# A change to a kernel

A Trainium2 kernel in raw Bass. Each change is traced through the code before it is run; then its result is given, and at the end why.

## The inputs

From the reference program:

~~~python
kernel_name = 'mk_conv_preact_d2_conv_nchw256_r2_5adcac'
_drawn_inputs = setup_inputs
def setup_inputs(seed: int=0):
    np.random.seed(seed)
    _w = jnp.asarray
    def _rec_inputs():
        import jax
        import jax.numpy as jnp
        _gk = jax.random.key(seed)
        x = -0.0003929 + 0.9999 * jax.random.normal(jax.random.fold_in(_gk, 1), (16, 128, 32, 32), jnp.float32)
        return x
    x = _rec_inputs()
    def _L0_conv_setup():
        import jax, jax.numpy as jnp
        import numpy as np
        from jax import lax
        BN_EPS = 1e-05
        key = jax.random.key(seed)
        ks = jax.random.split(key, 4)
        B, C1, H, W = (16, 128, 32, 32)
        E, C2, K = (4, 128, 3)
        x = jax.random.normal(ks[0], (B, C1, H, W), dtype=jnp.float32)
        w_route = jax.random.normal(ks[1], (E, C1), dtype=jnp.float32) * 0.02
        b_route = jnp.zeros((E,), dtype=jnp.float32)
        w_experts = jax.random.normal(ks[2], (E, C2, C1, K, K), dtype=jnp.float32) * 0.02
        bn_gamma = jnp.ones((C2,), dtype=jnp.float32)
        bn_beta = jnp.zeros((C2,), dtype=jnp.float32)
        bn_mean = jnp.zeros((C2,), dtype=jnp.float32)
        bn_var = jnp.ones((C2,), dtype=jnp.float32)
        return {'x': x, 'w_route': w_route, 'b_route': b_route, 'w_experts': w_experts, 'bn_gamma': bn_gamma, 'bn_beta': bn_beta, 'bn_mean': bn_mean, 'bn_var': bn_var}
    _L0_conv_all = _L0_conv_setup()
    _L0_conv_in = {k: v for k, v in _L0_conv_all.items() if k in ('w_route', 'b_route', 'w_experts', 'bn_gamma', 'bn_beta', 'bn_mean', 'bn_var')}
    del _L0_conv_all
    def _L1_conv_setup():
        import jax, jax.numpy as jnp
        import numpy as np
        key = jax.random.key(seed)
        kx, kw = jax.random.split(key)
        x = jax.random.normal(kx, (32, 128, 56, 56), dtype=jnp.float32)
        W = jax.random.normal(kw, (128, 128, 3, 3), dtype=jnp.float32)
        return {'x': x, 'W': W}
    _L1_conv_all = _L1_conv_setup()
    _L1_conv_in = {k: v for k, v in _L1_conv_all.items() if k in ('W',)}
    del _L1_conv_all
    return {'x': x, 'L0_conv_w_route': _L0_conv_in['w_route'], 'L0_conv_b_route': _L0_conv_in['b_route'], 'L0_conv_w_experts': _L0_conv_in['w_experts'], 'L0_conv_bn_gamma': _L0_conv_in['bn_gamma'], 'L0_conv_bn_beta': _L0_conv_in['bn_beta'], 'L0_conv_bn_mean': _L0_conv_in['bn_mean'], 'L0_conv_bn_var': _L0_conv_in['bn_var'], 'L1_conv_W': _L1_conv_in['W']}
def setup_inputs(seed=0):
    import zlib
    import numpy as np
    out = dict(_drawn_inputs(seed))
    spreads = {'L0_conv_b_route': (0.0, 0.381),
     'L0_conv_bn_gamma': (1.0, 0.2),
     'L0_conv_bn_beta': (0.0, 0.1),
     'L0_conv_bn_mean': (0.0, 0.1),
     'L0_conv_bn_var': (1.0, 0.2)}
    factors = {'L0_conv_w_route': 52.774}
    for name, (base, spread) in spreads.items():
        noise = np.random.default_rng([zlib.crc32(name.encode()), seed]).standard_normal(out[name].shape)
        drawn = base * np.exp(spread * noise) if base else spread * noise
        out[name] = jnp.asarray(drawn.astype(out[name].dtype))
    for name, factor in factors.items():
        out[name] = (out[name] * factor).astype(out[name].dtype)
    return out
~~~

## The kernel

This version passes the check below. Parts that the changes do not touch are left out, as marked.

~~~python
from contextlib import ExitStack
import numpy as np
import concourse.bass as bass
from concourse import mybir
F32 = mybir.dt.float32
F16 = mybir.dt.float16
I32 = mybir.dt.int32
ALU = mybir.AluOpType
ACT = mybir.ActivationFunctionType
B, C, H, W = 16, 128, 32, 32
E, K = 4, 3
HW = H * W
GSIZE = 4
PH = H + 2
KCO = K * C
BANK = 512
GN_EPS = 1e-5
BN_EPS = 1e-5
ACT_SCALE = 256.0
TILES, TROWS = H // 4, 4
POINTS = 6
M1, M2, P1, P2, P0, PINF = range(POINTS)
INVERSE_SCALE = -1.0 / 6.0
# ... lines 24 to 26 left out
DIRECT_PARTS = ((G1, (1,)), (G1, (0, 2)), (G0, (0, 1, 2)), (G2, (0, 1, 2)))
TAP_ORDER = (4, 3, 5, 1, 0, 2, 7, 6, 8)
MID, IN = 0, 1
LAG = 3
CHAINS = B + LAG
LATE = 1
LAST_TILES = 6
LAST_ROWS = LAST_TILES * TROWS
LAST_REST = H - LAST_ROWS + 1
LAST_SCALE = 64.0
# ... lines 37 to 41 left out
def build(nc, x, w_experts, w_sign, params, out):
    x_v = x.rearrange("b c h w -> b c (h w)")
    out_v = out.rearrange("b c h w -> b c (h w)")
# ... lines 45 to 47 left out
    with ExitStack() as ctx:
        def sb(name, shape, dt=F32):
            return ctx.enter_context(nc.sbuf_tensor(name, shape, dt))
        def psum(name, shape):
            return ctx.enter_context(nc.psum_tensor(name, shape, F32))
        def sem(name):
            return ctx.enter_context(nc.semaphore(name))
        X = sb("X", [C, B * HW])
# ... lines 56 to 62 left out
        V = [sb(f"V{p}", [C, TILES, POINTS, W]) for p in range(2)]
        minus = sb("minus", [C, BANK])
        sums = sb("sums", [C, TILES, 2, W])
        diffs = sb("diffs", [C, TILES, 2, W])
        outer = sb("outer", [C, TILES, 2, W])
        y = [sb(f"y{p}", [C, TILES, TROWS, W]) for p in range(2)]
        hn = sb("hn", [C, HW])
        last_size = LAST_TILES * POINTS * W + LAST_REST * W
        hi = [sb(f"hi{p}", [C, HW if p != (B - 1) % 2 else last_size], F16) for p in range(2)]
        lo = [sb(f"lo{p}", [C, HW if p != (B - 1) % 2 else last_size], F16) for p in range(2)]
        ev = [sb(f"ev{p}", [C, HW]) for p in range(2)]
        ws_raw = sb("ws_raw", [C, K * KCO])
        ws = sb("ws", [C, K * KCO], F16)
        wpoint = sb("wpoint", [C, 4, KCO], F16)
        prm = sb("prm", [C, P_COLS])
        ones = sb("ones", [C, C])
        ones16 = sb("ones16", [C, C], F16)
        gdist = sb("gdist", [C, C], I32)
        gge = sb("gge", [C, C])
        gmat = sb("gmat", [C, C])
# ... lines 83 to 88 stand in the diff
        bn_mscale = sb("bn_mscale", [C, 1])
        bn_shift = sb("bn_shift", [C, 1])
        bn_direct = sb("bn_direct", [C, 1])
        bn_tiles = sb("bn_tiles", [C, 1])
        bshare = sb("bshare", [C, E])
        wroute = sb("wroute", [C, E])
        parts = {i: sb(f"parts{i}", [C, n, 6]) for i, n in ((0, QUARTERS), (1, 2))}
        agg = {i: sb(f"agg{i}", [C, 2]) for i in (0, 1)}
        first_d = sb("first_d", [C, 1])
        first_dev = sb("first_dev", [C, E])
        last_gm = sb("last_gm", [C, 1])
        last_nm = sb("last_nm", [C, 1])
        last_ysum = sb("last_ysum", [C, 1])
        last_var = sb("last_var", [C, 1])
        last_spread = sb("last_spread", [C, 1])
        junk = {n: sb(f"junk_{n}", [C, HW]) for n in ("mean", "var", "mid")}
        warm_out = sb("warm_out", [C, 1])
        stats = sb("stats", [C, CHAINS, 4])
        base = sb("base", [C, 1])
        gdev2 = sb("gdev2", [C, CHAINS, 2])
# ... lines 109 to 113 left out
        ve = sb("ve", [C, CHAINS, 2])
        rstd = sb("rstd", [C, CHAINS, 2])
        nbias = sb("nbias", [C, CHAINS, 2])
        ysum = sb("ysum", [C, B])
        zr = sb("zr", [C, B])
        pooled = sb("pooled", [C, B, E])
        th = sb("th", [C, B, E])
        route = sb("route", [C, B, E])
        pb = psum("pb", [C, TILES, 2, W])
        pa = psum("pa", [C, TILES, 2, W])
        pe_ = psum("pe_", [C, TILES, 2, W])
        pc = psum("pc", [C, 2, BANK])
        pd = psum("pd", [C, 2, BANK])
        ps = psum("ps", [C, BANK])
        x_quarter_loaded = [sem(f"x_quarter_loaded{q}") for q in range(QUARTERS)]
        x_loaded = {i: sem(f"x_loaded{i}") for i in range(1, B)}
        we_loaded = [sem(f"we_loaded{g}") for g in range(K)]
        ws_loaded = sem("ws_loaded")
        prm_loaded = sem("prm_loaded")
        zeroed = sem("zeroed")
# ... lines 134 to 139 stand in the diff
        route_prm_ready = sem("route_prm_ready")
        ws_ready = sem("ws_ready")
        parts_ready = sem("parts_ready")
        agg_ready = sem("agg_ready")
        nm_in_ready = sem("nm_in_ready")
        nm_mid_ready = sem("nm_mid_ready")
        var_in_ready = sem("var_in_ready")
        var_mid_ready = sem("var_mid_ready")
        gnm_ready = sem("gnm_ready")
        base_ready = sem("base_ready")
        gdev2_ready = sem("gdev2_ready")
        less_ready = sem("less_ready")
        dev_ready = sem("dev_ready")
        dev2_ready = sem("dev2_ready")
        spread_ready = sem("spread_ready")
        gvar_ready = sem("gvar_ready")
        ve_ready = sem("ve_ready")
        rstd_ready = sem("rstd_ready")
        nbias_mid_ready = sem("nbias_mid_ready")
# ... lines 159 to 183 left out
        silu_ready = sem("silu_ready")
# ... lines 185 to 194 left out
        last_m_ready = sem("last_m_ready")
# ... lines 196 to 201 left out
        h_ready = sem("h_ready")
# ... lines 203 to 209 left out
        out_ready = sem("out_ready")
        stored = sem("stored")
        ND = 1
        DVE_RESIDUAL = (0, B - 1)
        def img(i):
            return X[:, i * HW:(i + 1) * HW]
        def quarter(q):
            n = HW // QUARTERS
            return img(0)[:, q * n:(q + 1) * n]
# ... lines 219 to 235 left out
        def direct_bank(i):
            return (pc, pd)[i + 2 - ND]
# ... lines 238 to 259 left out
        def h_before(i):
            return sum(1 for j in DVE_RESIDUAL if j < i)
        def wait_h(eng, i):
            if i == B - 1:
                eng.wait_ge(h_ready, h_before(i) + 2)
            elif i in DVE_RESIDUAL:
                eng.wait_ge(h_ready, h_before(i) + 1)
# ... lines 267 to 272 left out
        def plane(part, i):
            return part[i % 2][:, 0:HW].rearrange("p (h w) -> p h w", w=W)
# ... lines 275 to 284 left out
        def reach(k, first, last, size):
            return max(first, 1 - k), min(last, size + 1 - k)
        block = ctx.enter_context(nc.Block())
        @block.sync
        def _(sp):
            def load(i):
                sp.dma_start(img(i), x_v[i, :, :]).then_inc(x_loaded[i], 16)
            def load_row(slot, row):
                sp.dma_start(we[:, :, slot, :], we_v[:, row, :, :]).then_inc(we_loaded[slot], 16)
            for q in (0, 2):
                sp.dma_start(quarter(q), x_quarters[0, q, :, :]).then_inc(x_quarter_loaded[q], 16)
            sp.dma_start(prm[:], params).then_inc(prm_loaded, 16)
            load(1)
            load_row(G1, 1)
            load_row(G0, 0)
            load_row(G2, 2)
            load(2)
            load(3)
            sp.dma_start(ws_raw[:], ws_v).then_inc(ws_loaded, 16)
            for i in range(4, B):
                sp.wait_ge(x_loaded[i - 3], 16)
                load(i)
# ... lines 307 to 318 stand in the diff
        def _(pool):
            g = nc.gpsimd
            def power(c):
                a, b = cols(c)
                if c == 0:
                    pool.wait_ge(first_ve_ready, 1)
                else:
                    pool.wait_ge(ve_ready, c)
                g.tensor_tensor(rstd[:, c, a:b], ve[:, c, a:b], nhalf[:, a:b], ALU.pow).then_inc(rstd_ready, 1)
            def residual(i):
                pool.wait_ge(silu_ready, silus(i))
                g.dma_start(img(i), flat3(y[i % 2][:]), accum_op=ALU.add).then_inc(added[i % 2], 16)
            def add_output(i):
                pool.wait_ge(h_stored[i], 16)
                pool.wait_ge(evacuated, i + 1)
                g.dma_start(out_v[i, :, :], ev[i % 2][:], accum_op=ALU.add).then_inc(out_added[i % 2], 16)
            g.memset(nhalf[:], -0.5).then_inc(zeroed, 1)
            g.memset(ones16[:], 1.0).then_inc(zeroed, 1)
            g.memset(ones[:], 1.0).then_inc(zeroed, 1)
            g.memset(epsilon[:, 0:1], GN_EPS / ACT_SCALE ** 2).then_inc(zeroed, 1)
            g.iota(gdist[:], [[GSIZE, C // GSIZE], [0, GSIZE]], base=0, channel_multiplier=-1) \
             .then_inc(gdist_ready, 1)
# ... lines 341 to 346 stand in the diff
            for c in range(LAG):
                power(c)
            for t in range(ND):
                if t not in DVE_RESIDUAL:
                    residual(t)
            for t in range(1, B + 1):
                power(t + LAG - 1)
                if 0 <= t - 2 < B - LATE:
                    add_output(t - 2)
                if ND <= t < B and t not in DVE_RESIDUAL:
                    residual(t)
        @block.tensor
        def _(pe):
            mm_ = nc.tensor.matmul
            def warm(products):
                for n in range(products):
                    mm_(pd[:, 0, 0:C], ones16[:], ones16[:], start=True, stop=True)
            def first_group_mean():
                pe.wait_ge(agg_ready, 1)
                mm_(gnm(0, IN), gneg[:], agg[0][:, 0:1], start=True, stop=True).then_inc(gnm_ready, 1)
# ... lines 367 to 372 left out
            def group_mean(c):
# ... lines 374 to 379 left out
                mm_(gnm(c, k), gmat[:], nm(c, k), start=True, stop=True).then_inc(gnm_ready, 1)
            def group_var(c):
# ... lines 382 to 387 left out
                mm_(gvar(c, k), gmat[:], data, start=True, stop=True).then_inc(gvar_ready, 1)
            def group_stats(c):
# ... lines 390 to 395 left out
                mm_(gstats(c, 0, 4, step), gmat[:], stats[:, c, 0:4:step], start=True, stop=True).then_inc(gvar_ready, 1)
            def route_logits(i):
                pe.wait_ge(pooled_ready, i + 1)
                mm_(logits(i), ones[:], pooled[:, i, :], start=True, stop=True).then_inc(logits_ready, 1)
            def direct_part(i, part, half, some=slice(None)):
                slot, taps = DIRECT_PARTS[part]
                ky = {G0: 0, G1: 1, G2: 2}[slot]
                last = part == len(DIRECT_PARTS) - 1
# ... lines 404 to 408 left out
                r0, r1 = reach(ky, half * (H // 2), (half + 1) * (H // 2), H)
                rows = direct_bank(i)[:, half, :].rearrange("p (h w) -> p h w", w=W)
                for kx in taps[some]:
                    c0, c1 = reach(kx, 0, W, W)
                    mm = mm_(rows[:, r0 - half * (H // 2):r1 - half * (H // 2), c0:c1],
                             U[i % RING][:, slot, kx * C:(kx + 1) * C],
                             xn[i % RING][:, r0 + ky:r1 + ky, c0 + kx - 1:c1 + kx - 1],
                             start=(part == 0), stop=(last and kx == taps[-1]))
                if last and kx == taps[-1]:
                    mm.then_inc(direct_ready, 1)
            def point(t, bank, j, k, weights):
                for n, kx in enumerate(KX_ORDER):
                    c0, c1 = reach(kx, 0, W, W)
                    mm = mm_(bank[:, :, j, c0:c1], weights[:, kx * C:(kx + 1) * C],
# ... lines 423 to 447 left out
            def product(i, part, tap, first, last):
                ky, kx = tap // K, tap % K
                r0, r1 = reach(ky, first // W, last // W, H)
                c0, c1 = reach(kx, 0, W, W)
                rows = pc[:, first // BANK, 0:last - first].rearrange("p (h w) -> p h w", w=W)
                mm = mm_(rows[:, r0 - first // W:r1 - first // W, c0:c1], ws[:, tap * C:(tap + 1) * C],
                         plane((hi, lo)[part], i)[:, r0 + ky - 1:r1 + ky - 1, c0 + kx - 1:c1 + kx - 1],
                         start=(part == 0 and tap == TAP_ORDER[0]), stop=(part == 1 and tap == TAP_ORDER[-1]))
                if part == 1 and tap == TAP_ORDER[-1]:
                    mm.then_inc(conv_ready, 1)
            def sign_half(i, part, half, taps=TAP_ORDER):
# ... lines 459 to 464 left out
                for tap in taps:
                    product(i, part, tap, half * BANK, (half + 1) * BANK)
            def last_pair(part, n):
                r = rank(B)
                bank, points = ((pb, (M1, M2)), (pa, (P1, P2)), (pe_, (P0, PINF)))[n]
                if part == 0:
                    pe.wait_ge(last_hi_ready, n + 1)
                    if n == 0:
                        pe.wait_ge(sign_points_ready, 4)
                        pe.wait_ge(minus_ready, r)
                    elif n == 1:
                        pe.wait_ge(sums_ready, 2 * r)
                    else:
                        pe.wait_ge(y_ready, 4 * r + 2)
                else:
                    pe.wait_ge(last_lo_ready, n + 1)
                for j, k in enumerate(points):
                    weights = ws[:, (k - P0) * 2 * KCO:((k - P0) * 2 + 1) * KCO] if k >= P0 else wpoint[:, k, :]
                    for m, kx in enumerate(KX_ORDER):
                        c0, c1 = reach(kx, 0, W, W)
                        mm = mm_(bank[:, 0:LAST_TILES, j, c0:c1], weights[:, kx * C:(kx + 1) * C],
                                 last_points((hi, lo)[part])[:, :, k, c0 + kx - 1:c1 + kx - 1],
# ... lines 487 to 497 stand in the diff
                    c0, c1 = reach(kx, 0, W, W)
# ... lines 499 to 513 stand in the diff
            pe.wait_ge(gmat_ready, 2)
            first_group_mean()
            warm(WARM[1])
            group_var(0)
            warm(WARM[2])
            route_logits(0)
            warm(WARM[3])
            group_mean(1)
            warm(WARM[4])
            direct_part(0, 0, 0)
            group_var(1)
            direct_part(0, 0, 1)
            direct_part(0, 1, 0)
            route_logits(1)
            direct_part(0, 1, 1)
            direct_part(0, 2, 0)
            group_mean(2)
            direct_part(0, 2, 1, slice(0, 2))
            group_var(2)
            direct_part(0, 2, 1, slice(2, 3))
            direct_part(0, 3, 0)
            direct_part(0, 3, 1)
            route_logits(2)
            for t in range(1, B + 1):
                c = t + LAG - 1
                if t < B:
                    minus_points(t)
                    if t > 1:
                        group_stats(c)
                    plus_points(t)
                    if t == 1:
                        group_stats(c)
                    end_points(t)
                if t == 1:
                    pe.wait_ge(ws_ready, 1)
                if t == B:
                    sign_conv_last()
                elif t == B - 1:
                    sign_half(t - 1, 0, 0)
                    sign_half(t - 1, 0, 1, TAP_ORDER[:5])
# ... lines 554 to 559 stand in the diff
                else:
                    sign_half(t - 1, 0, 0)
                    sign_half(t - 1, 0, 1)
                    if c < B:
                        route_logits(c)
                    sign_half(t - 1, 1, 0)
                    sign_half(t - 1, 1, 1)
        @block.scalar
        def _(act):
            activation = nc.scalar.activation
            def mean_in(i):
                act.wait_ge(x_loaded[i], 16)
                wait(act, nm_in_ready, i)
                activation(junk["mean"][:], img(i), ACT.Identity, scale=-1.0 / HW,
                           accum_out=nm(i, IN)).then_inc(nm_in_ready, 1)
            def var_in(i):
                act.wait_ge(nm_in_ready, i + 1)
                wait(act, var_in_ready, i)
                activation(junk["var"][:], img(i), ACT.Square, bias=nm(i, IN),
                           accum_out=var[:, i, IN:IN + 1]).then_inc(var_in_ready, 1)
            def mean_mid(i):
                c = i + LAG
                act.wait_ge(silu_ready, silus(i))
                activation(nm(c, MID), ysum[:, i:i + 1], ACT.Identity, bias=nm(i, IN),
                           scale=-1.0 / HW).then_inc(nm_mid_ready, 1)
            def var_mid(i):
# ... lines 586 to 589 left out
                activation(junk["mid"][:], img(i), ACT.Square, bias=nm(c, MID),
                           accum_out=var[:, c, MID:MID + 1]).then_inc(var_mid_ready, 1)
            def last_mean():
                i, c = B - 1, CHAINS - 1
                act.wait_ge(silu_ready, silus(i) - 1)
                activation(last_nm[:], ysum[:, i:i + 1], ACT.Identity, bias=nm(i, IN),
                           scale=-1.0 / HW).then_inc(last_nm_ready, 1)
                act.wait_ge(silu_ready, silus(i))
                act.wait_ge(last_nm_ready, 1)
                activation(nm(c, MID), last_ysum[:], ACT.Identity, bias=last_nm[:, 0:1],
                           scale=-1.0 / HW).then_inc(nm_mid_ready, 1)
            def last_variance():
                i, c = B - 1, CHAINS - 1
                act.wait_ge(nm_mid_ready, i + 1)
                for half in range(2):
                    act.wait_ge(h_ready, h_before(i) + half + 1)
                    wait(act, var_mid_ready, i + half)
                    activation(junk["mid"][:, 0:BANK], img(i)[:, half * BANK:(half + 1) * BANK], ACT.Square,
                               bias=nm(c, MID),
                               accum_out=(var[:, c, MID:MID + 1], last_var[:])[half]).then_inc(var_mid_ready, 1)
                    if half == 0:
# ... lines 611 to 613 left out
                        activation(last_spread[:], dev2[:, c, MID:MID + 1], ACT.Identity, bias=var[:, c, MID:MID + 1],
                                   scale=float(HW)).then_inc(last_spread_ready, 1)
# ... lines 616 to 619 left out
            def squares(c):
# ... lines 621 to 629 left out
                if in_one(c):
                    act.wait_ge(base_ready, 1)
                    activation(dev2[:, c, a:b], stats[:, c, a:b], ACT.Square, bias=base[:, 0:1]).then_inc(dev2_ready, 1)
                else:
                    activation(dev2[:, c, a:b], gnm(c, a), ACT.Square, bias=nm(c, a),
                               scale=-1.0).then_inc(dev2_ready, 1)
            def add_variance(c, k):
# ... lines 637 to 641 left out
                activation(spread(c, k), dev2[:, c, k:k + 1], ACT.Identity, bias=var[:, c, k:k + 1],
                           scale=float(HW)).then_inc(spread_ready, 1)
            def deviation(c):
                if c < B:
                    act.wait_ge(nm_in_ready, c + 1)
                    activation(dev[:, c:c + 1], gnm(c, IN), ACT.Identity, bias=nm(c, IN), scale=-1.0) \
# ... lines 648 to 652 left out
            def variance(c):
                k = cols(c)[0]
                last = c == CHAINS - 1
                act.wait_ge(gvar_ready, c + 1)
                activation(ve[:, c, k:k + 1], gvar(c, k), ACT.Identity, bias=epsilon[:, last:last + 1],
                           scale=1.0 / (HW * (LAST_SCALE if last else ACT_SCALE) ** 2)).then_inc(ve_ready, 1)
            def variances(c):
                a, b = cols(c)
                act.wait_ge(gvar_ready, c + 1)
                activation(gdev2[:, c, a:b], gstats(c, a, b), ACT.Square, bias=base[:, 0:1]).then_inc(gdev2_ready, 1)
                act.wait_ge(gdev2_ready, c - LAG + 1)
                activation(less[:, c, a:b], gdev2[:, c, a:b], ACT.Identity, bias=epsilon[:, 0:1],
                           scale=-1.0 / ACT_SCALE ** 2).then_inc(less_ready, 1)
                act.wait_ge(less_ready, c - LAG + 1)
                for k in range(a, b):
                    op = activation(ve[:, c, k:k + 1], gvar(c, k), ACT.Identity, bias=less[:, c, k:k + 1],
                                    scale=1.0 / (HW * ACT_SCALE ** 2))
                op.then_inc(ve_ready, 1)
            def bias(c, k):
                act.wait_ge(rstd_ready, c + 1)
                activation(nbias[:, c, k:k + 1], gnm(c, k), ACT.Copy,
                           scale=rstd[:, c, k:k + 1]).then_inc((nbias_mid_ready, nbias_in_ready)[k], 1)
            def pooled_plane(i):
                act.wait_ge(dev_ready, i)
                act.wait_ge(rstd_ready, i + 1)
                activation(zr[:, i:i + 1], dev[:, i:i + 1], ACT.Copy, scale=rstd[:, i, IN:IN + 1]) \
                    .then_inc(zr_ready, 1)
            def normalise(i):
# ... lines 681 to 684 left out
                normalise_rows(i, 0, H)
            def normalise_rows(i, first, last):
                act.wait_ge(nbias_in_ready, i + 1)
                activation(xn[i % RING][:, 1 + first:1 + last, :],
                           img(i).rearrange("p (h w) -> p h w", h=H)[:, first:last, :], ACT.Identity,
                           bias=nbias[:, i, IN:IN + 1], scale=rstd[:, i, IN:IN + 1]).then_inc(xn_ready, 1)
            def routing(i):
                act.wait_ge(logits_ready, i + 1)
                activation(th[:, i, :], logits(i), ACT.Tanh, scale=0.5).then_inc(th_ready, 1)
                act.wait_ge(th_ready, i + 1)
                activation(route[:, i, :], th[:, i, :], ACT.Copy, bias=0.5, scale=0.5).then_inc(route_ready, 1)
            def mix(i):
# ... lines 697 to 703 left out
                activation(flat(U[i % RING][:]), flat(we[:, 0, :, :]), ACT.Copy,
                           scale=route[:, i, 0:1]).then_inc(mix_first, 1)
            def mix_first_part(i, part):
                act.wait_ge(route_ready, i + 1)
                act.wait_ge(we_loaded[DIRECT_PARTS[part][0]], 16)
                activation(kernel_part(U[i % RING], part), kernel_part(we[:, 0, :, :], part), ACT.Copy,
                           scale=route[:, i, 0:1]).then_inc(mix_first, 1)
            def sign_weights():
                act.wait_ge(ws_loaded, 16)
                activation(ws[:], ws_raw[:], ACT.Sign).then_inc(ws_ready, 1)
            def copy_minus(t):
# ... lines 715 to 717 left out
                activation(minus[:], flat3(pb[:]), ACT.Copy).then_inc(minus_ready, 1)
            def silu(i):
                if i == 0:
                    act.wait_ge(bn_ready, 5)
                if i < ND:
                    act.wait_ge(direct_ready, 2 * (i + 1))
                    activation(flat3(y[i % 2][:]), flat(direct_bank(i)[:]), ACT.Silu, bias=bn_shift[:, 0:1],
                               scale=bn_direct[:, 0:1], accum_out=ysum[:, i:i + 1]).then_inc(silu_ready, 1)
                elif i < B - 1:
                    act.wait_ge(y_ready, 4 * (rank(i) + 1))
                    activation(flat3(y[i % 2][:]), flat3(y[i % 2][:]), ACT.Silu, bias=bn_shift[:, 0:1],
                               scale=bn_tiles[:, 0:1], accum_out=ysum[:, i:i + 1]).then_inc(silu_ready, 1)
                else:
                    for half in range(2):
                        act.wait_ge(y_ready, 4 * rank(i) + 4 + 2 * half)
                        part = flat3(y[i % 2][:, half * (TILES // 2):(half + 1) * (TILES // 2), :, :])
                        activation(part, part, ACT.Silu, bias=bn_shift[:, 0:1], scale=bn_tiles[:, 0:1],
                                   accum_out=(ysum[:, i:i + 1], last_ysum[:])[half]).then_inc(silu_ready, 1)
            def split_hi(i):
# ... lines 737 to 740 left out
                for first, last in ((0, H // 2 + 1), (H // 2 + 1, H)) if i == 0 else ((0, H),):
                    activation(plane(hi, i)[:, first:last, :], img(i).rearrange("p (h w) -> p h w", h=H)[:, first:last, :],
                               ACT.Identity, bias=nbias[:, c, MID:MID + 1], scale=rstd[:, c, MID:MID + 1]) \
                        .then_inc(hi_ready, 1)
            def split_hn(i):
                c = i + LAG
                wait(act, lo_ready, i)
                activation(hn[:], img(i), ACT.Identity, bias=nbias[:, c, MID:MID + 1],
                           scale=rstd[:, c, MID:MID + 1]).then_inc(hn_ready, 1)
            def last_hi():
                c = CHAINS - 1
                act.wait_ge(rstd_ready, c + 1)
                act.wait_ge(conv_ready, 2 * (B - 2))
                for n, k in enumerate((M1, P1, P0)):
                    act.wait_ge(last_v_ready, (2, 4, 5)[n])
                    activation(last_points(hi)[:, :, k:k + 2, :], V[0][:, 0:LAST_TILES, k:k + 2, :], ACT.Copy,
                               scale=rstd[:, c, MID:MID + 1]).then_inc(last_hi_ready, 1)
                activation(last_rest(hi), xn[1][:, LAST_ROWS:H + 1, :], ACT.Copy,
                           scale=rstd[:, c, MID:MID + 1]).then_inc(last_hi_ready, 1)
            def last_copy_minus():
                act.wait_ge(last_m_ready, 1)
# ... lines 762 to 767 stand in the diff
                    act.wait_ge(out_added[i % 2], 16 * (i // 2))
                activation(ev[i % 2][:], flat(pc[:]), ACT.Copy, scale=1.0 / ACT_SCALE).then_inc(evacuated, 1)
            for q in (1, 3):
                act.dma_start(quarter(q), x_quarters[0, q, :, :]).then_inc(x_quarter_loaded[q], 16)
            act.wait_ge(zeroed, 1)
            activation(warm_out[:], nhalf[:, 0:1], ACT.Silu)
            act.wait_ge(zeroed, 5 + RING)
            bias(0, IN)
            routing(0)
            mix_first_part(0, 0)
            mix_first_part(0, 1)
            deviations(1)
            normalise_rows(0, H // 2 + 1, H)
            mix_first_part(0, 2)
            variance(1)
            bias(1, IN)
            pooled_plane(1)
            normalise(1)
            mix_first_part(0, 3)
# ... lines 787 to 826 left out
                if c < B:
                    normalise(c)
                if t > 1:
                    silu(t)
                if 1 < t < B - 1:
                    mean_mid(t)
                if c + 1 < B:
                    mean_in(c + 1)
                if c < B:
                    routing(c)
                    mix(c)
                if c + 1 < B:
                    var_in(c + 1)
                if c + 1 < CHAINS - 1:
                    squares(c + 1)
                if c + 1 < B:
                    add_variance(c + 1, IN)
            last_mean()
            last_variance()
            variance(CHAINS - 1)
# ... lines 847 to 852 stand in the diff
            def group_matrix():
                dve.wait_ge(gdist_ready, 1)
                v.tensor_scalar(gge[:], gdist[:], -float(GSIZE - 1), 1.0 / GSIZE, ALU.is_ge, ALU.mult) \
                 .then_inc(gge_ready, 1)
                dve.wait_ge(gge_ready, 1)
                v.scalar_tensor_tensor(out=gmat[:], in0=gdist[:], scalar=0.0, in1=gge[:], op0=ALU.is_le,
                                       op1=ALU.mult).then_inc(gmat_ready, 1)
                dve.wait_ge(gmat_ready, 1)
                v.tensor_scalar(gneg[:], gmat[:], -1.0, None, ALU.mult).then_inc(gmat_ready, 1)
            def parameters():
                dve.wait_ge(prm_loaded, 16)
                v.tensor_scalar(bn_ve[:], prm[:, P_VAR:P_VAR + 1], BN_EPS, None, ALU.add).then_inc(bn_ve_ready, 1)
                v.tensor_scalar(bshare[:], prm[:, P_BROUTE:P_BROUTE + E], 1.0 / C, None, ALU.mult) \
                 .then_inc(route_prm_ready, 1)
                v.tensor_scalar(wroute[:], prm[:, P_WROUTE:P_WROUTE + E], -1.0 / ACT_SCALE, None, ALU.mult) \
                 .then_inc(route_prm_ready, 1)
            def bn_factor():
                dve.wait_ge(bn_rs_ready, 1)
                v.tensor_tensor(bn_full[:], bn_rs[:], prm[:, P_GAMMA:P_GAMMA + 1], ALU.mult).then_inc(bn_ready, 1)
            def bn_scales():
# ... lines 873 to 881 left out
            def part_stats(i, n):
                size = HW // parts[i].shape[1]
                v.bn_stats(parts[i][:, n, :], img(i)[:, n * size:(n + 1) * size]).then_inc(parts_ready, 1)
# ... lines 885 to 887 left out
            def columns(i):
                dve.wait_ge(agg_ready, i + 1)
                v.tensor_scalar(nm(i, IN), agg[i][:, 0:1], -1.0, None, ALU.mult).then_inc(nm_in_ready, 1)
                v.tensor_scalar(var[:, i, IN:IN + 1], agg[i][:, 1:2], float(HW), None, ALU.mult) \
# ... lines 892 to 899 left out
            def first_routes():
# ... lines 901 to 903 left out
                v.tensor_scalar(base[:], agg[0][:, 0:1], first_d[:, 0:1], None, ALU.subtract).then_inc(base_ready, 1)
# ... lines 905 to 913 left out
            def top_rows():
                dve.wait_ge(nbias_in_ready, 1)
                dve.wait_ge(zeroed, 4 + RING)
                last = H // 2 + 1
                v.tensor_scalar(xn[0][:, 1:1 + last, :], img(0).rearrange("p (h w) -> p h w", h=H)[:, 0:last, :],
# ... lines 919 to 950 left out
            def kernel_rows(i, sign):
# ... lines 952 to 954 left out
                first = M1 if sign < 0 else P1
                dve.wait_ge(even_ready, 2 * r + 1)
                v.tensor_tensor(um[:, first, :], even[:, 0, :], u[:, G1, :], ALU.subtract if sign < 0 else ALU.add) \
                 .then_inc(kernel_ready, 1)
                dve.wait_ge(even_ready, 2 * r + 2)
                v.scalar_tensor_tensor(out=um[:, first + 1, :], in0=u[:, G1, :], scalar=2.0 * sign,
                                       in1=even[:, 1, :], op0=ALU.mult, op1=ALU.add).then_inc(kernel_ready, 1)
            def all_rows(i):
# ... lines 963 to 965 left out
                v.scalar_tensor_tensor(out=flat3(e_rows[:]), in0=flat(xn[i % RING][:, 0:H, :]), scalar=-4.0,
                                       in1=flat(xn[i % RING][:, 2:2 + H, :]), op0=ALU.mult, op1=ALU.add) \
                 .then_inc(e_ready, 1)
            def inner_rows(i):
                if i < ND or i >= B:
                    return
                rows = lambda first: xn[i % RING][:, first:first + H, :].rearrange("p (t k) w -> p t (k w)", k=TROWS)
# ... lines 973 to 1005 left out
            def inverse_inner(t):
# ... lines 1007 to 1013 left out
                if t >= 2:
                    if t - 2 in DVE_RESIDUAL:
                        dve.wait_ge(h_ready, h_before(t - 2) + 1)
# ... lines 1017 to 1021 left out
            def inverse_outer(t):
# ... lines 1023 to 1025 left out
                for a, b in ((0, TILES // 2), (TILES // 2, TILES)) if t == B - 1 else ((0, TILES),):
                    for k, row, scale in ((0, 0, K_ZERO), (1, 3, K_INF)):
                        v.scalar_tensor_tensor(out=yt[:, a:b, row, :], in0=pe_[:, a:b, k, :], scalar=scale,
                                               in1=outer[:, a:b, k, :], op0=ALU.mult, op1=ALU.add) \
                         .then_inc(y_ready, 1)
            def residual(i):
                dve.wait_ge(silu_ready, silus(i))
                v.tensor_tensor(img(i), flat3(y[i % 2][:]), img(i), ALU.add).then_inc(h_ready, 1)
            def residual_last():
                i = B - 1
                for half in range(2):
                    dve.wait_ge(silu_ready, silus(i) - 1 + half)
                    part = img(i)[:, half * BANK:(half + 1) * BANK]
                    rows = flat3(y[i % 2][:, half * (TILES // 2):(half + 1) * (TILES // 2), :, :])
                    v.tensor_tensor(part, rows, part, ALU.add).then_inc(h_ready, 1)
            def low_part(i):
                dve.wait_ge(hn_ready, i + 1)
                dve.wait_ge(hi_ready, his(i))
                if i >= 2:
                    dve.wait_ge(conv_ready, 2 * (i - 1))
                v.tensor_tensor(lo[i % 2][:, 0:HW], hn[:], hi[i % 2][:, 0:HW], ALU.subtract).then_inc(lo_ready, 1)
            def sign_points():
                dve.wait_ge(ws_ready, 1)
                dve.wait_ge(conv_ready, 2 * (B - 2))
                g = lambda row: ws[:, row * KCO:(row + 1) * KCO]
                even_s = lo[(B - 1) % 2][:, 0:2 * KCO].rearrange("p (k n) -> p k n", k=2)
                v.tensor_tensor(even_s[:, 0, :], g(0), g(2), ALU.add).then_inc(sign_even_ready, 1)
                v.scalar_tensor_tensor(out=even_s[:, 1, :], in0=g(2), scalar=4.0, in1=g(0), op0=ALU.mult,
                                       op1=ALU.add).then_inc(sign_even_ready, 1)
                dve.wait_ge(sign_even_ready, 2)
                for k, op, scale in ((M1, ALU.subtract, -2.0), (P1, ALU.add, 2.0)):
# ... lines 1057 to 1062 stand in the diff
                v.tensor_scalar(last_gm[:], gnm(c, MID), 1.0, None, ALU.mult).then_inc(last_gm_ready, 1)
                dve.wait_ge(last_gm_ready, 1)
                dve.wait_ge(h_ready, h_before(i) + 2)
                v.tensor_scalar(xn[1][:, 1:1 + H, :], img(i).rearrange("p (h w) -> p h w", h=H), last_gm[:, 0:1], None,
                                ALU.add).then_inc(centred, 1)
            def last_rows_of_points():
                dve.wait_ge(centred, 1)
                n = LAST_ROWS
                v.scalar_tensor_tensor(out=flat3(e_rows[:, 0:LAST_TILES]), in0=flat(xn[1][:, 0:n, :]), scalar=-4.0,
                                       in1=flat(xn[1][:, 2:2 + n, :]), op0=ALU.mult, op1=ALU.add) \
                 .then_inc(last_e_ready, 1)
                rows = lambda first: xn[1][:, first:first + n, :].rearrange("p (t k) w -> p t (k w)", k=TROWS)
                v.tensor_tensor(f_rows[:, 0:LAST_TILES].rearrange("p t k w -> p t (k w)"), rows(2)[:, :, W:3 * W],
                                rows(0)[:, :, W:3 * W], ALU.subtract).then_inc(last_f_ready, 1)
            def last_transform():
                er, fr, vi = e_rows[:, 0:LAST_TILES], f_rows[:, 0:LAST_TILES], V[0][:, 0:LAST_TILES]
                dve.wait_ge(last_e_ready, 1)
                dve.wait_ge(last_f_ready, 1)
                for k, op, scale in ((M1, ALU.subtract, -2.0), (P1, ALU.add, 2.0)):
                    v.tensor_tensor(vi[:, :, k, :], er[:, :, 2, :], er[:, :, 1, :], op).then_inc(last_v_ready, 1)
                    v.scalar_tensor_tensor(out=vi[:, :, k + 1, :], in0=fr[:, :, 0, :], scalar=scale,
# ... lines 1084 to 1087 left out
            def last_low_parts():
# ... lines 1089 to 1098 left out
                v.scalar_tensor_tensor(out=last_rest(lo), in0=xn[1][:, LAST_ROWS:H + 1, :],
                                       scalar=rstd[:, c, MID:MID + 1], in1=last_rest(hi), op0=ALU.mult,
                                       op1=ALU.subtract).then_inc(last_lo_ready, 1)
            def last_inverse():
                n, scale = LAST_TILES * 2 * W, INVERSE_SCALE / LAST_SCALE
                dve.wait_ge(last_minus_ready, 1)
                dve.wait_ge(last_m_ready, 2)
                v.tensor_tensor(flat3(sums[:])[:, 0:n], flat3(pa[:])[:, 0:n], minus[:, 0:n], ALU.add) \
                 .then_inc(last_sums_ready, 1)
                v.tensor_tensor(flat3(diffs[:])[:, 0:n], flat3(pa[:])[:, 0:n], minus[:, 0:n], ALU.subtract) \
                 .then_inc(last_sums_ready, 1)
                sm, df, yt = sums[:, 0:LAST_TILES], diffs[:, 0:LAST_TILES], y[0][:, 0:LAST_TILES]
                wait_h(dve, B - 2)
                dve.wait_ge(last_sums_ready, 1)
                v.tensor_tensor(yt[:, :, 2, :], sm[:, :, 0, :], sm[:, :, 1, :], ALU.subtract) \
                 .then_inc(last_rows_ready, 1)
                v.scalar_tensor_tensor(out=yt[:, :, 0, :], in0=sm[:, :, 1, :], scalar=-0.25, in1=sm[:, :, 0, :],
                                       op0=ALU.mult, op1=ALU.add).then_inc(last_rows_ready, 1)
                dve.wait_ge(last_sums_ready, 2)
                v.scalar_tensor_tensor(out=yt[:, :, 1, :], in0=df[:, :, 1, :], scalar=-0.5, in1=df[:, :, 0, :],
                                       op0=ALU.mult, op1=ALU.add).then_inc(last_rows_ready, 1)
                v.scalar_tensor_tensor(out=yt[:, :, 3, :], in0=df[:, :, 1, :], scalar=-2.0, in1=df[:, :, 0, :],
                                       op0=ALU.mult, op1=ALU.add).then_inc(last_rows_ready, 1)
                dve.wait_ge(last_rows_ready, 4)
                part = img(B - 1)[:, 0:LAST_ROWS * W]
                v.scalar_tensor_tensor(out=part, in0=flat3(yt), scalar=scale, in1=part, op0=ALU.mult, op1=ALU.add) \
# ... lines 1125 to 1141 stand in the diff
                part_stats(0, q)
            aggregate(0)
            parameters()
            columns(0)
            first_spread()
            first_routes()
            first_variance()
            dve.wait_ge(x_loaded[1], 16)
            part_stats(1, 0)
            first_pooled()
            part_stats(1, 1)
            top_rows()
            aggregate(1)
            columns(1)
            for part in range(2):
                for x in (1, 2, 3):
                    mix_part(part, x)
            mix_part(2, 1)
            pool_routes(1)
            mix_part(2, 2)
# ... lines 1162 to 1211 left out
def kernel(x, L0_conv_w_route, L0_conv_b_route, L0_conv_w_experts, L0_conv_bn_gamma, L0_conv_bn_beta,
# ... lines 1213 to 1226 left out
    out = nc.dram_tensor("out", (B, C, H, W), F32, kind="ExternalOutput").ap()
# ... lines 1228 to 1230 left out
~~~

## The check

Each version is built for the chip and then run in the instruction-level simulator with its race detector on. The run must end, and the outputs must be finite and agree with the reference within bounds. A version can fail by a data race, a semaphore race, a deadlock, NaN or inf, wrong values, a read of memory that it has not written, or a refusal by the build. The simulator fills memory that was never written with NaN and refuses most reads of bytes that still belong to an earlier tile.

## Change 1, to the kernel above

~~~diff
--- before.py
+++ after.py
@@ -83,6 +83,8 @@
         gneg = sb("gneg", [C, C])
         nhalf = sb("nhalf", [C, 2])
         epsilon = sb("epsilon", [C, 2])
+        eye = gge
+        last_out = ws_raw[:, 0:HW - LAST_ROWS * W]
         bn_ve = sb("bn_ve", [C, 1])
         bn_rs = sb("bn_rs", [C, 1])
         bn_full = sb("bn_full", [C, 1])
@@ -134,6 +136,8 @@
         gdist_ready = sem("gdist_ready")
         gge_ready = sem("gge_ready")
         gmat_ready = sem("gmat_ready")
+        eye_ready = sem("eye_ready")
+        last_out_ready = sem("last_out_ready")
         bn_ve_ready = sem("bn_ve_ready")
         bn_rs_ready = sem("bn_rs_ready")
         bn_ready = sem("bn_ready")
@@ -307,12 +311,9 @@
             for i in range(B - LATE):
                 wait_h(sp, i)
                 sp.dma_start(out_v[i, :, :], img(i)).then_inc(h_stored[i], 16)
-            done = 0
-            for first, last, ready in ((0, LAST_ROWS * W, 2), (LAST_ROWS * W, HW, 3)):
-                done += 1
-                sp.wait_ge(out_ready, ready)
-                sp.dma_start(out_v[B - 1, :, first:last], img(B - 1)[:, first:last]).then_inc(stored, 16)
-            sp.wait_ge(stored, 16 * done)
+            sp.wait_ge(out_ready, 2)
+            sp.dma_start(out_v[B - 1, :, 0:LAST_ROWS * W], img(B - 1)[:, 0:LAST_ROWS * W]).then_inc(stored, 16)
+            sp.wait_ge(stored, 32)
             for p in range(2):
                 sp.wait_ge(out_added[p], 16 * ((B - LATE + 1 - p) // 2))
         @block.gpsimd
@@ -341,6 +342,8 @@
             for p in range(RING):
                 g.memset(xn[p][:, 0:PH:PH - 1, :], 0.0).then_inc(zeroed, 1)
             g.memset(epsilon[:, 1:2], GN_EPS / LAST_SCALE ** 2).then_inc(zeroed, 1)
+            pool.wait_ge(gmat_ready, 1)
+            g.iota(gdist[:], [[1, C]], base=0, channel_multiplier=-1).then_inc(gdist_ready, 1)
             pool.wait_ge(zeroed, 1)
             pool.wait_ge(bn_ve_ready, 1)
             g.tensor_tensor(bn_rs[:], bn_ve[:], nhalf[:, 0:1], ALU.pow).then_inc(bn_rs_ready, 1)
@@ -487,11 +490,14 @@
                                  start=(part == j == m == 0), stop=(part == j == 1 and m == K - 1))
                 if part == 1:
                     mm.then_inc(last_m_ready, 1)
+            def last_residual():
+                pe.wait_ge(silu_ready, 1)
+                pe.wait_ge(eye_ready, 1)
+                pe.wait_ge(h_ready, h_before(B - 1) + 2)
+                mm_(pd[:, 0, 0:(H - LAST_ROWS) * W], eye[:], img(B - 1)[:, LAST_ROWS * W:HW], start=True, stop=False)
             def last_direct(part):
                 (pe.wait_ge(last_hi_ready, 4) if part == 0 else pe.wait_ge(last_lo_ready, 4))
                 rows = pd[:, 0, 0:(H - LAST_ROWS) * W].rearrange("p (h w) -> p h w", w=W)
-                if part == 0:
-                    pe.wait_ge(silu_ready, 1)
                 for tap in TAP_ORDER:
                     ky, kx = tap // K, tap % K
                     r0, r1 = reach(ky, LAST_ROWS, H, H)
@@ -499,15 +505,17 @@
                     first = r0 + ky - 1 - (LAST_ROWS - 1)
                     mm = mm_(rows[:, r0 - LAST_ROWS:r1 - LAST_ROWS, c0:c1], ws[:, tap * C:(tap + 1) * C],
                              last_rest((hi, lo)[part])[:, first:first + r1 - r0, c0 + kx - 1:c1 + kx - 1],
-                             start=(part == 0 and tap == TAP_ORDER[0]), stop=(part == 1 and tap == TAP_ORDER[-1]))
+                             start=False, stop=(part == 1 and tap == TAP_ORDER[-1]))
                 if part == 1:
                     mm.then_inc(last_m_ready, 1)
             def sign_conv_last():
-                for n in range(3):
+                for n in range(2):
                     last_pair(0, n)
                     last_pair(1, n)
                 last_direct(0)
                 last_direct(1)
+                last_pair(0, 2)
+                last_pair(1, 2)
             pe.wait_ge(zeroed, 2)
             warm(WARM[0])
             pe.wait_ge(zeroed, 3)
@@ -554,6 +562,7 @@
                     group_mean(c + 1)
                     sign_half(t - 1, 0, 1, TAP_ORDER[5:])
                     sign_half(t - 1, 1, 0, TAP_ORDER[:5])
+                    last_residual()
                     group_var(c + 1)
                     sign_half(t - 1, 1, 0, TAP_ORDER[5:])
                     sign_half(t - 1, 1, 1)
@@ -762,6 +771,12 @@
                 act.wait_ge(sums_ready, 2 * rank(B))
                 activation(minus[:, 0:LAST_TILES * 2 * W], flat3(pb[:])[:, 0:LAST_TILES * 2 * W],
                            ACT.Copy).then_inc(last_minus_ready, 1)
+            def last_direct_out():
+                act.wait_ge(last_m_ready, 3)
+                activation(last_out, pd[:, 0, 0:(H - LAST_ROWS) * W], ACT.Copy,
+                           scale=1.0 / LAST_SCALE).then_inc(last_out_ready, 1)
+                act.wait_ge(last_out_ready, 1)
+                act.dma_start(out_v[B - 1, :, LAST_ROWS * W:HW], last_out).then_inc(stored, 16)
             def evacuate(i):
                 act.wait_ge(conv_ready, 2 * (i + 1))
                 if i >= 2:
@@ -847,6 +862,7 @@
             last_hi()
             evacuate(B - 2)
             last_copy_minus()
+            last_direct_out()
         @block.vector
         def _(dve):
             v = nc.vector
@@ -1057,6 +1073,9 @@
                     v.tensor_tensor(wpoint[:, k, :], even_s[:, 0, :], g(1), op).then_inc(sign_points_ready, 1)
                     v.scalar_tensor_tensor(out=wpoint[:, k + 1, :], in0=g(1), scalar=scale, in1=even_s[:, 1, :],
                                            op0=ALU.mult, op1=ALU.add).then_inc(sign_points_ready, 1)
+                dve.wait_ge(gdist_ready, 2)
+                dve.wait_ge(gmat_ready, 2)
+                v.tensor_scalar(eye[:], gdist[:], 0.0, LAST_SCALE, ALU.is_equal, ALU.mult).then_inc(eye_ready, 1)
             def centre_last():
                 i, c = B - 1, CHAINS - 1
                 dve.wait_ge(gnm_ready, gnm_chain(c))
@@ -1125,17 +1144,13 @@
                  .then_inc(inner_added, 1)
             def last_outputs():
                 dve.wait_ge(inner_added, 1)
-                dve.wait_ge(last_m_ready, 3)
+                dve.wait_ge(last_m_ready, 4)
                 rows = img(B - 1).rearrange("p (t k w) -> p t k w", k=TROWS, w=W)
                 for k, row, scale in ((0, 0, K_ZERO), (1, 3, K_INF)):
                     part = rows[:, 0:LAST_TILES, row, :]
                     v.scalar_tensor_tensor(out=part, in0=pe_[:, 0:LAST_TILES, k, :],
                                            scalar=scale * INVERSE_SCALE / LAST_SCALE, in1=part,
                                            op0=ALU.mult, op1=ALU.add).then_inc(out_ready, 1)
-                dve.wait_ge(last_m_ready, 4)
-                part = img(B - 1)[:, LAST_ROWS * W:HW]
-                v.scalar_tensor_tensor(out=part, in0=pd[:, 0, 0:(H - LAST_ROWS) * W], scalar=1.0 / LAST_SCALE,
-                                       in1=part, op0=ALU.mult, op1=ALU.add).then_inc(out_ready, 1)
             group_matrix()
             for q in range(QUARTERS):
                 dve.wait_ge(x_quarter_loaded[q], 16)
~~~

### Trace

1. Hunks, in order.
 - `eye = gge` and `last_out = ws_raw[:, 0:256]` (1024 − 24·32 = 256): aliases, no new bytes.
 - Two new semaphores, `eye_ready` and `last_out_ready`.
 - SP stores only columns 0:768 of the last image and waits `stored` 32.
 - Pool waits `gmat_ready` 1, then rewrites `gdist` with a second iota.
 - PE: a new `last_residual` writes `pd[:, 0, 0:256]` with `start=True`; `last_direct` uses `start=False`; `sign_conv_last` moves pair 2 after the direct part.
 - PE at t = 15: `last_residual()` before `group_var(c + 1)`.
 - ACT: `last_direct_out` reads pd into `last_out` and issues a DMA.
 - DVE: `eye` is written at the end of `sign_points`; `last_outputs` waits `last_m_ready` 4 and drops its third product.

2. Is `gdist` overwritten too early? DVE reads it for `gge`, waits `gge_ready`, then reads it again for `gmat`, whose completion makes `gmat_ready` 1. Pool's second iota waits for that value, so both readers are finished. DVE's first wait, `gdist_ready` 1, can be met only by the first iota, because the second follows `gmat_ready`. Pool has issued its first iota before this wait, so no cycle forms. The memsets counted by `zeroed` (5 + RING) all precede the new wait and keep their count.

3. Values and legality of `eye`: the iota gives j − p in I32; `is_equal` 0.0 and `mult` by 64 give a diagonal of 64 in F32 `gge`. The earlier DVE code already feeds I32 `gdist` to `tensor_scalar` with F32 output. `gge`'s last reader is the `gmat` op, and `dve.wait_ge(gmat_ready, 2)` follows it. PE waits `eye_ready` 1, which has a single increment after the loop over M1 and P1.

4. `last_residual` operands: `eye[:]` is F32 [128,128], `img(15)[:, 768:1024]` is F32 [128,256], and the output is 256 F32 columns, 1024 bytes within pd's first bank. Is the image final? `h_before(15)` counts j = 0 only, so the wait is for `h_ready` 3: one from `residual(0)`, two from `residual_last`. The second half covers columns 512:1024, so the operand is complete. Later writers of `img(15)`: `last_inverse` touches 0:768, and `last_outputs` touches tiles 0..5, also 0:768. None overlaps.

5. Is pd free? `direct_bank(0)` is `(pc, pd)[1]` = pd; `silu(0)` reads it and gives the first `silu_ready`. `pe.wait_ge(silu_ready, 1)` moved out of `last_direct` into `last_residual`, which runs earlier on PE, so the removed wait is retained at the first writer.

6. Do intervening matmuls clear the open group's bits? The Trainium skill's PSUM page says a first matmul clears the whole bank in the quadrants it writes. Between the residual and `last_direct` come `group_var(18)`, sign halves into pc, and pairs into pb and pa. The place of `gvar` is in left-out lines. However, `group_var(1)` is issued with `start=True` between `direct_part(0, 0, 0)` and the later parts accumulating into pd half 0, so at least there `gvar` is outside pd's bank 0. `ps` is the remaining bank. Nothing printed places it in pd.

7. Accumulation: the residual sets bits over all 256 columns. `last_direct`'s taps, nine per part, then add, including edge taps that cover fewer columns. The former start on centre tap 4 is no longer needed. The convolution carries a factor 64 (`variance` uses `LAST_SCALE` for the last chain), the residual also 64, and ACT multiplies by 1/64. The old expression, product/64 plus image, is reproduced. F32 and F16 products both accumulate in F32 PSUM.

8. Does the early wait on PE close a cycle? At t = 15, `group_mean(18)` precedes the residual. `h_ready` 3 needs `silu(15)`, which needs `y_ready` from DVE's `inverse_outer(15)`, which reads `pe_` from `end_points(15)`, already issued on PE. `group_var(18)` needs `last_variance`, which itself waits `h_ready` 3 for its second half, so that dependency existed.

9. What about `eye_ready`? `sign_points` waits `conv_ready` 28, two per image for images 0..13, issued by the end of t = 14. Its call position on DVE is left out. It stores `even_s` in `lo[1]`, where `last_low_parts` later writes the last low planes, so it has to precede `last_low_parts`, the printed DVE function needing `rstd` for the last chain. `centre_last` needs `gnm_ready` from `group_mean(18)`, ahead of the residual, and `h_ready` 3, which the residual waits for too. `last_transform` prints waits on DVE's own results, apart from left-out 1084 to 1087. No printed route leads from `eye_ready` back to PE work after the residual.

10. Reordered pairs: `last_m_ready` becomes 1 after pair 0, 2 after pair 1, 3 after direct, 4 after pair 2. ACT's copy of minus waits 1, `last_inverse` waits 2, `last_direct_out` waits 3, and `last_outputs` waits 4 before reading `pe_`. Each matches, and the skill's TensorE page says matmuls complete in program order. `last_direct` waits hi 4 and lo 4, the last increments from `last_hi` and `last_low_parts`; the later pair 2 then finds 3 satisfied. Neither producer's printed lines wait for pair 2.

11. Bank conflicts at the end: ACT reads pd bank 0 after value 3 while PE writes `pe_`, a different bank. DVE reads pa or, after 4, `pe_`. No PE write to pd follows `last_direct(1)`. The old DVE reader of pd is gone.

12. `last_out`: `ws_raw` was loaded by DMA, and `sign_weights` waits `ws_loaded` 16 and reads it on ACT. PE waited `ws_ready` 1 at t = 1, so `last_m_ready` 3 implies that read is done. The activation writes [128,256] from [128,256], and `act.wait_ge(last_out_ready, 1)` stands before the DMA from the same bytes. ACT already issues DMAs at the start.

13. Stores: SP's 16 and ACT's 16 make `stored` 32. The DMA page warns that intermediate values do not identify one DMA; here only the full total is waited on, so both have landed. DRAM ranges 0:768 and 768:1024 are disjoint. `out_ready` now receives exactly two increments, and SP waits 2.

14. Weighing: the riskiest new access is the PSUM group held open in pd bank 0 across other groups. It is covered by the separate banks in the printed matmuls and by the `silu_ready` wait. The wait on `eye_ready` before `group_var(18)` is next, limited by `even_s` sharing `lo[1]`. No failing line was found; the forecast is a pass, with residual doubt on the left-out DVE call order.

Verdict before the run: it passes the check (chance of passing: 88 in 100).

### Result

The version passed the check. It also gave the right result on a Trainium2 chip.

## Why change 1 passed

A near version was refused by the build:

~~~text
AssertionError: ran out of SBUF while allocating tensor zr (dt.float32[128, 16]); need 64B, have 0B (base=229344, top=229344)
  line 1243, in kernel: build(nc, *args, out)
  line 121, in build: zr = sb("zr", [C, B])
  line 50, in sb: return ctx.enter_context(nc.sbuf_tensor(name, shape, dt))
~~~

From that version to this one:

~~~diff
--- before.py
+++ after.py
@@ -84,7 +84,6 @@
         nhalf = sb("nhalf", [C, 2])
         epsilon = sb("epsilon", [C, 2])
-        idist = sb("idist", [C, C], I32)
-        eye = sb("eye", [C, C])
-        last_out = sb("last_out", [C, HW - LAST_ROWS * W])
+        eye = gge
+        last_out = ws_raw[:, 0:HW - LAST_ROWS * W]
         bn_ve = sb("bn_ve", [C, 1])
         bn_rs = sb("bn_rs", [C, 1])
@@ -138,5 +137,4 @@
         gge_ready = sem("gge_ready")
         gmat_ready = sem("gmat_ready")
-        idist_ready = sem("idist_ready")
         eye_ready = sem("eye_ready")
         last_out_ready = sem("last_out_ready")
@@ -345,5 +343,6 @@
                 g.memset(xn[p][:, 0:PH:PH - 1, :], 0.0).then_inc(zeroed, 1)
             g.memset(epsilon[:, 1:2], GN_EPS / LAST_SCALE ** 2).then_inc(zeroed, 1)
-            g.iota(idist[:], [[1, C]], base=0, channel_multiplier=-1).then_inc(idist_ready, 1)
+            pool.wait_ge(gmat_ready, 1)
+            g.iota(gdist[:], [[1, C]], base=0, channel_multiplier=-1).then_inc(gdist_ready, 1)
             pool.wait_ge(zeroed, 1)
             pool.wait_ge(bn_ve_ready, 1)
@@ -775,8 +774,8 @@
             def last_direct_out():
                 act.wait_ge(last_m_ready, 3)
-                activation(last_out[:], pd[:, 0, 0:(H - LAST_ROWS) * W], ACT.Copy,
+                activation(last_out, pd[:, 0, 0:(H - LAST_ROWS) * W], ACT.Copy,
                            scale=1.0 / LAST_SCALE).then_inc(last_out_ready, 1)
                 act.wait_ge(last_out_ready, 1)
-                act.dma_start(out_v[B - 1, :, LAST_ROWS * W:HW], last_out[:]).then_inc(stored, 16)
+                act.dma_start(out_v[B - 1, :, LAST_ROWS * W:HW], last_out).then_inc(stored, 16)
             def evacuate(i):
                 act.wait_ge(conv_ready, 2 * (i + 1))
@@ -1075,6 +1074,7 @@
                     v.scalar_tensor_tensor(out=wpoint[:, k + 1, :], in0=g(1), scalar=scale, in1=even_s[:, 1, :],
                                            op0=ALU.mult, op1=ALU.add).then_inc(sign_points_ready, 1)
-                dve.wait_ge(idist_ready, 1)
-                v.tensor_scalar(eye[:], idist[:], 0.0, LAST_SCALE, ALU.is_equal, ALU.mult).then_inc(eye_ready, 1)
+                dve.wait_ge(gdist_ready, 2)
+                dve.wait_ge(gmat_ready, 2)
+                v.tensor_scalar(eye[:], gdist[:], 0.0, LAST_SCALE, ALU.is_equal, ALU.mult).then_inc(eye_ready, 1)
             def centre_last():
                 i, c = B - 1, CHAINS - 1
~~~

The most fragile place is storage, and it holds because `eye = gge`, `last_out = ws_raw[:, 0:HW - LAST_ROWS * W]` and the second iota into `gdist` allocate nothing.

The near version allocated `idist` (512 B a partition), `eye` (512 B) and `last_out` (1024 B): 2048 B. Its message says `zr` needed 64 B and had 0 B, with base equal to top at 229344. From `zr` on, the printed tensors `zr`, `pooled`, `th` and `route` need 832 B, so aliasing frees enough, leaving about 1216 B. The deciding rule is the builder's limit, taken from the message.

Reuse creates three ordering needs. `pool.wait_ge(gmat_ready, 1)` keeps the new iota after both printed reads of `gdist`. `dve.wait_ge(gmat_ready, 2)` follows the `gmat` operation, the last printed reader of `gge`, and `dve.wait_ge(gdist_ready, 2)` makes `eye` read the second iota. `act.wait_ge(last_m_ready, 3)` comes after PE's `ws_ready` wait, so `sign_weights` has finished reading `ws_raw`. Removing any of these waits was not run.

The trace in hindsight. The forecast was right. Steps 2, 3 and 12 decided it: they close the three reuses, and step 1 notes that the aliases add no bytes. Recounted: 5 + RING `zeroed` increments, `h_ready` 3, `conv_ready` 28, `last_m_ready` 1 to 4, and 256 columns all match the printed lines.

Step 6 rested on the unprinted place of `gvar`, and step 9 on the unprinted DVE call order. The pass settles that neither spoils this run, with the right result on the chip as well. The trace formed no SBUF total; none was needed, since this version allocates no new tensor.

To carry over. When a change avoids new SBUF tensors by renaming old ones, check for each renamed buffer that a wait puts the new write after the last old reader and that the new reader waits for the second write, not the first.
